# Interleave the score, numerator and denominator matmuls more finely in the cross-attention step loop

A Trainium2 kernel in raw Bass, reviewed for correctness before it was run.

## The reference

~~~python
import numpy as np
import jax
import jax.numpy as jnp
def _softmax(x, axis=-1):
    return jax.nn.softmax(x, axis=axis)
def _gelu(x):
    return jax.nn.gelu(x, approximate=True)
def _silu(x):
    return jax.nn.silu(x)
def _sigmoid(x):
    return jax.nn.sigmoid(x)
def _layernorm(x, axis=-1, eps=1e-05):
    m = jnp.mean(x, axis=axis, keepdims=True)
    v = jnp.var(x, axis=axis, keepdims=True)
    return (x - m) / jnp.sqrt(v + eps)
def _scatter_add(tgt, idx, src, axis=0):
    return tgt.at[idx].add(src)
def _segment_sum(src, seg, n):
    return jax.ops.segment_sum(src, seg, n)
kernel_name = 'mk_decoder_postln_d1_seqx_r2_44c2c3'
def setup_inputs(seed: int=0):
    np.random.seed(seed)
    _w = jnp.asarray
    def _rec_inputs():
        import jax
        import jax.numpy as jnp
        _rk = jax.random.key(seed)
        x = -0.0002928 + 1 * jax.random.normal(jax.random.fold_in(_rk, 1), (2, 1024, 512), jnp.float32)
        _lenS = 1024 - jax.random.randint(jax.random.fold_in(_rk, 7), (2,), 0, max(1, 1024 // 4) + 1, jnp.int32)
        _lenS2 = 2048 - jax.random.randint(jax.random.fold_in(_rk, 8), (2,), 0, max(1, 2048 // 4) + 1, jnp.int32)
        _ctx_1024P = jax.random.normal(jax.random.fold_in(_rk, 11), (2, 16, 512), jnp.float32)
        _ctx_1024c = jax.random.dirichlet(jax.random.fold_in(_rk, 511), 0.3 * jnp.ones((16,), jnp.float32), (2, 2048))
        _ctx_1024t = jnp.einsum('bsk,bkd->bsd', _ctx_1024c, _ctx_1024P)
        _ctx_1024t = _ctx_1024t * jax.lax.rsqrt(jnp.mean(jnp.square(_ctx_1024t)) + 1e-12) * 0.953939
        ctx_1024 = -1.39393e-06 + 0.999914 * (_ctx_1024t + 0.3 * jax.random.normal(jax.random.fold_in(_rk, 611), (2, 2048, 512), jnp.float32))
        return (x, ctx_1024)
    x, ctx_1024 = _rec_inputs()
    def _L0_attn_setup():
        import jax, jax.numpy as jnp
        import numpy as np
        B, T, C = (4, 2048, 512)
        H = 16
        D = C // H
        W_SCALE = 0.02
        key = jax.random.key(seed)
        ks = jax.random.split(key, 9)
        inp = {'x': jax.random.normal(ks[0], (B, T, C), dtype=jnp.float32)}
        for i, nm in enumerate(['q', 'k', 'v', 'o']):
            inp[f'W{nm}'] = jax.random.normal(ks[1 + i], (C, C), dtype=jnp.float32) * W_SCALE
            inp[f'b{nm}'] = jnp.zeros((C,), dtype=jnp.float32)
        return inp
    _L0_attn_all = _L0_attn_setup()
    _L0_attn_in = {k: v for k, v in _L0_attn_all.items() if k in ('Wq', 'bq', 'Wk', 'bk', 'Wv', 'bv', 'Wo', 'bo')}
    del _L0_attn_all
    def _L0_xattn_setup():
        import jax, jax.numpy as jnp
        import numpy as np
        DIM = 512
        HEADS = 16
        HEAD_DIM = DIM // HEADS
        SCALE = HEAD_DIM ** (-0.5)
        key = jax.random.key(seed)
        ks = jax.random.split(key, 7)
        b, n = (2, 1024)
        x1 = jax.random.normal(ks[0], (b, n, DIM), dtype=jnp.float32)
        x2 = jax.random.normal(ks[1], (b, n, DIM), dtype=jnp.float32)
        s = DIM ** (-0.5)
        wq = jax.random.normal(ks[2], (DIM, DIM), dtype=jnp.float32) * s
        wk = jax.random.normal(ks[3], (DIM, DIM), dtype=jnp.float32) * s
        wv = jax.random.normal(ks[4], (DIM, DIM), dtype=jnp.float32) * s
        wo = jax.random.normal(ks[5], (DIM, DIM), dtype=jnp.float32) * s
        bo = jax.random.normal(ks[6], (DIM,), dtype=jnp.float32) * 0.01
        return {'x1': x1, 'x2': x2, 'wq': wq, 'wk': wk, 'wv': wv, 'wo': wo, 'bo': bo}
    _L0_xattn_all = _L0_xattn_setup()
    _L0_xattn_in = {k: v for k, v in _L0_xattn_all.items() if k in ('wq', 'wk', 'wv', 'wo', 'bo')}
    del _L0_xattn_all
    def _L0_ffn_setup():
        import math
        import jax, jax.numpy as jnp
        import numpy as np
        E = 8
        K = 2
        CF = 1.25
        D = 512
        F = 1024
        B, S = (4, 1024)
        key = jax.random.key(seed)
        ks = jax.random.split(key, 8)
        sd = 1.0 / math.sqrt(D)
        sf = 1.0 / math.sqrt(F)
        return {'x': jax.random.normal(ks[0], (B, S, D), jnp.float32), 'router_w': jax.random.normal(ks[1], (D, E), jnp.float32) * sd, 'router_b': jnp.zeros((E,), jnp.float32), 'w1': jax.random.normal(ks[2], (E, D, F), jnp.float32) * sd, 'b1': jax.random.normal(ks[3], (E, F), jnp.float32) * 0.01, 'w2': jax.random.normal(ks[4], (E, F, D), jnp.float32) * sf, 'b2': jax.random.normal(ks[5], (E, D), jnp.float32) * 0.01}
    _L0_ffn_all = _L0_ffn_setup()
    _L0_ffn_in = {k: v for k, v in _L0_ffn_all.items() if k in ('router_w', 'router_b', 'w1', 'b1', 'w2', 'b2')}
    del _L0_ffn_all
    return {'x': x, 'ctx_1024': ctx_1024, 'L0_attn_Wq': _L0_attn_in['Wq'], 'L0_attn_bq': _L0_attn_in['bq'], 'L0_attn_Wk': _L0_attn_in['Wk'], 'L0_attn_bk': _L0_attn_in['bk'], 'L0_attn_Wv': _L0_attn_in['Wv'], 'L0_attn_bv': _L0_attn_in['bv'], 'L0_attn_Wo': _L0_attn_in['Wo'], 'L0_attn_bo': _L0_attn_in['bo'], 'L0_xattn_wq': _L0_xattn_in['wq'], 'L0_xattn_wk': _L0_xattn_in['wk'], 'L0_xattn_wv': _L0_xattn_in['wv'], 'L0_xattn_wo': _L0_xattn_in['wo'], 'L0_xattn_bo': _L0_xattn_in['bo'], 'L0_ffn_router_w': _L0_ffn_in['router_w'], 'L0_ffn_router_b': _L0_ffn_in['router_b'], 'L0_ffn_w1': _L0_ffn_in['w1'], 'L0_ffn_b1': _L0_ffn_in['b1'], 'L0_ffn_w2': _L0_ffn_in['w2'], 'L0_ffn_b2': _L0_ffn_in['b2']}
def reference(x, ctx_1024, L0_attn_Wq, L0_attn_bq, L0_attn_Wk, L0_attn_bk, L0_attn_Wv, L0_attn_bv, L0_attn_Wo, L0_attn_bo, L0_xattn_wq, L0_xattn_wk, L0_xattn_wv, L0_xattn_wo, L0_xattn_bo, L0_ffn_router_w, L0_ffn_router_b, L0_ffn_w1, L0_ffn_b1, L0_ffn_w2, L0_ffn_b2):
    import jax
    import jax.numpy as jnp
    def _L0_attn_ref(x, Wq, bq, Wk, bk, Wv, bv, Wo, bo):
        import jax, jax.numpy as jnp
        import numpy as np
        B, T, C = (4, 2048, 512)
        H = 16
        D = C // H
        W_SCALE = 0.02
        Bx, Tx, Cx = x.shape
        q = (x @ Wq.T + bq).reshape(Bx, Tx, H, D)
        k = (x @ Wk.T + bk).reshape(Bx, Tx, H, D)
        v = (x @ Wv.T + bv).reshape(Bx, Tx, H, D)
        q = jax.nn.elu(q) + 1.0
        k = jax.nn.elu(k) + 1.0
        kv = jnp.einsum('bthd,bthe->bhde', k, v)
        denom = jnp.einsum('bthd,bhd->bth', q, k.sum(axis=1))
        num = jnp.einsum('bthd,bhde->bthe', q, kv)
        out = num / jnp.clip(denom, 1e-06, None)[..., None]
        out = out.reshape(Bx, Tx, Cx)
        return out @ Wo.T + bo
    def _L0_xattn_ref(x1, x2, wq, wk, wv, wo, bo):
        import jax, jax.numpy as jnp
        import numpy as np
        DIM = 512
        HEADS = 16
        HEAD_DIM = DIM // HEADS
        SCALE = HEAD_DIM ** (-0.5)
        b, n, _ = x1.shape
        m = x2.shape[1]
        q = (x1 @ wq.T).reshape(b, n, HEADS, HEAD_DIM).transpose(0, 2, 1, 3)
        k = (x2 @ wk.T).reshape(b, m, HEADS, HEAD_DIM).transpose(0, 2, 1, 3)
        v = (x2 @ wv.T).reshape(b, m, HEADS, HEAD_DIM).transpose(0, 2, 1, 3)
        dots = jnp.einsum('bhnd,bhmd->bhnm', q, k) * SCALE
        attn = jax.nn.softmax(dots, axis=-1)
        out = jnp.einsum('bhnm,bhmd->bhnd', attn, v)
        out = out.transpose(0, 2, 1, 3).reshape(b, n, DIM)
        return out @ wo.T + bo
    def _L0_ffn_ref(x, router_w, router_b, w1, b1, w2, b2):
        import math
        import jax, jax.numpy as jnp
        import numpy as np
        E = 8
        K = 2
        CF = 1.25
        D = 512
        F = 1024
        B, S = (4, 1024)
        b, s, d = x.shape
        xf = x.reshape(-1, d)
        T = b * s
        A = T * K
        cap = max(1, int(math.ceil(CF * A / E)))
        logits = xf @ router_w + router_b
        probs = jax.nn.softmax(logits, axis=-1)
        topk_p, topk_i = jax.lax.top_k(probs, K)
        topk_p = topk_p / jnp.clip(topk_p.sum(-1, keepdims=True), 1e-09)
        a_tok = jnp.repeat(jnp.arange(T), K)
        a_exp = topk_i.reshape(-1)
        a_w = topk_p.reshape(-1)
        order = jnp.argsort(a_exp)
        se, st, sw = (a_exp[order], a_tok[order], a_w[order])
        counts = jnp.bincount(se, length=E)
        starts = jnp.cumsum(counts) - counts
        rank = jnp.arange(A) - starts[se]
        keep = rank < cap
        slot = jnp.where(keep, se * cap + rank, E * cap)
        buf = jnp.zeros((E * cap + 1, d), x.dtype).at[slot].set(xf[st])
        buf = buf[:-1].reshape(E, cap, d)
        h = jax.nn.gelu(jnp.einsum('ecd,edf->ecf', buf, w1) + b1[:, None, :], approximate=False)
        eo = jnp.einsum('ecf,efd->ecd', h, w2) + b2[:, None, :]
        eo_flat = jnp.concatenate([eo.reshape(E * cap, d), jnp.zeros((1, d), x.dtype)], axis=0)
        w = jnp.where(keep, sw, 0.0)[:, None]
        out = jnp.zeros_like(xf).at[st].add(eo_flat[slot] * w)
        return out.reshape(b, s, d)
    x = _layernorm(x + _L0_attn_ref(x, L0_attn_Wq, L0_attn_bq, L0_attn_Wk, L0_attn_bk, L0_attn_Wv, L0_attn_bv, L0_attn_Wo, L0_attn_bo), axis=-1)
    x = _layernorm(x + _L0_xattn_ref(x, ctx_1024, L0_xattn_wq, L0_xattn_wk, L0_xattn_wv, L0_xattn_wo, L0_xattn_bo), axis=-1)
    x = _layernorm(x + _L0_ffn_ref(x, L0_ffn_router_w, L0_ffn_router_b, L0_ffn_w1, L0_ffn_b1, L0_ffn_w2, L0_ffn_b2), axis=-1)
    return x
_drawn_inputs = setup_inputs
def setup_inputs(seed=0):
    import zlib
    import numpy as np
    out = dict(_drawn_inputs(seed))
    spreads = {'L0_attn_bq': (0.0, 0.8),
     'L0_attn_bk': (0.0, 0.8),
     'L0_attn_bv': (0.0, 0.1),
     'L0_attn_bo': (0.0, 0.1),
     'L0_ffn_router_b': (0.0, 0.1)}
    factors = {'L0_attn_Wq': 8.0, 'L0_attn_Wk': 5.138, 'L0_ffn_b1': 8.0, 'L0_ffn_b2': 8.0}
    for name, (base, spread) in spreads.items():
        noise = np.random.default_rng([zlib.crc32(name.encode()), seed]).standard_normal(out[name].shape)
        drawn = base * np.exp(spread * noise) if base else spread * noise
        out[name] = jnp.asarray(drawn.astype(out[name].dtype))
    for name, factor in factors.items():
        out[name] = (out[name] * factor).astype(out[name].dtype)
    return out
~~~

## The kernel before

This version passed the check below.

Parts that the change does not touch are left out, as marked.

~~~python
import numpy as np
from contextlib import ExitStack
import concourse.bass as bass
from concourse import mybir
F32 = mybir.dt.float32
F32R = mybir.dt.float32r
I32 = mybir.dt.int32
U32 = mybir.dt.uint32
ALU = mybir.AluOpType
ACT = mybir.ActivationFunctionType
AX = mybir.AxisListType
P = 128
B, T, M, D = 2, 1024, 2048, 512
H, DH = 16, 32
HG = P // DH
NG = H // HG
NC = D // P
NT = T // P
NTOK = B * T
MT = M // P
HALF = 512
NH = T // HALF
E, F, TOPK = 8, 1024, 2
NF = F // P
CAP = -(-5 * NTOK * TOPK // (4 * E))
NS = CAP // P
SLOTS = E * CAP
SCALE = float(DH) ** -0.5
EPS = 1e-5
STK = 3 * DH
SHIFT = 2
RSQRT_MAGIC = 0x5F3759DF
class Engine:
# ... lines 34 to 45 left out
    def run(self, fn, *args, **kw):
        self.count += 1
        self.queue.append((fn, args, kw, self.sem, 1))
        return (self.sem, self.count)
    def then(self, fn, *args, **kw):
        if self.count:
            self.wait((self.sem, self.count))
        return self.run(fn, *args, **kw)
    def dma(self, stream, out, in_, **kw):
        stream.count += 16
        self.queue.append((self.handle.dma_start, (out, in_), kw, stream.sem, 16))
        return (stream.sem, stream.count)
    def indirect(self, stream, **kw):
        stream.count += 16
        self.queue.append((self.handle.indirect_dma_start, (), kw, stream.sem, 16))
        return (stream.sem, stream.count)
    def last(self):
        return (self.sem, self.count) if self.count else None
    def emit(self):
        for fn, args, kw, sem, by in self.queue:
# ... lines 66 to 71 left out
class Stream:
    def __init__(self, sem):
        self.sem, self.count = sem, 0
    def all(self):
        return (self.sem, self.count) if self.count else None
def program(nc, t):
    ctx = ExitStack()
    with ctx:
        def sem(name):
            return ctx.enter_context(nc.semaphore(name))
# ... lines 82 to 88 left out
        def stream(name):
            streams.append(Stream(sem(name)))
            return streams[-1]
        def streams_of(name, n):
            return [stream(f"{name}{i}") for i in range(n)]
        def sb(scope, name, shape, dt=F32):
            return scope.enter_context(nc.sbuf_tensor(name, shape, dt))
        V, S, G = nc.vector, nc.scalar, nc.gpsimd
        q_parts = nc.dram_tensor("q_parts", (B, H, 2, DH, T), F32).ap()
        k_parts = nc.dram_tensor("k_parts", (B, H, 2, DH, M), F32).ap()
        v_rows = nc.dram_tensor("v_rows", (B, NG, P, MT, P), F32).ap()
        x1_rows = nc.dram_tensor("x1_rows", (NTOK, D), F32).ap()
        x2_rows = nc.dram_tensor("x2_rows", (NTOK + P, D), F32).ap()
        y_rows = nc.dram_tensor("y_rows", (NTOK + P, D), F32).ap()
        slot_table = nc.dram_tensor("slot_table", (SLOTS + P, 2), I32).ap()
        pairs = [ctx.enter_context(nc.psum_tensor(f"banks{2 * i}", [P, 2, HALF], F32)) for i in range(4)]
        bank_free = [None] * 8
        def bank(i):
            return pairs[i // 2][:, i % 2, :]
        def accumulate(out, operands, start=True, stop=True):
            for n, (lhsT, rhs) in enumerate(operands):
                first, last = start and n == 0, stop and n == len(operands) - 1
                issue = pe.run if n == len(operands) - 1 else pe.quiet
                done = issue(nc.tensor.matmul, out, lhsT, rhs, start=first, stop=last)
            return done
        identity = sb(ctx, "identity", [P, P])
        same_head = sb(ctx, "same_head", [P, P])
# ... lines 116 to 139 left out
        def rsqrt_of_variances(n):
# ... lines 141 to 145 left out
            for _ in range(4):
                dve.then(V.tensor_tensor, b, y, y, ALU.mult)
                dve.then(V.tensor_tensor, b, b, a, ALU.mult)
                done = dve.then(V.scalar_tensor_tensor, y, b, 1.5, y, ALU.add, ALU.mult)
            return done
        def tile_statistics(row, n):
            dve.then(V.bn_stats, stats[:, :], row)
            return dve.then(V.bn_aggr, mean_var[:, n, :], stats[:, :])
        def normalise(out, row, n):
            return dve.run(V.tensor_scalar, out, row, mean_var[:, n, 0:1], rs_y[:, n:n + 1],
                           ALU.subtract, ALU.mult)
        def join(*extra):
# ... lines 158 to 163 left out
        with ExitStack() as scope:
# ... lines 165 to 187 left out
            def load_weight(name, src):
                return sp.dma(w_in[name], weights[name][:, :, :], t[src].rearrange("(c p) n -> p c n", p=P))
            ready = {}
            xt_ready = [None] * B
# ... lines 192 to 207 left out
            def next_bank():
                nonlocal turn
                i = turn % 8
                turn += 1
                pe.wait(bank_free[i])
                return i
            exp_free = [None, None]
            for b in range(B):
# ... lines 216 to 245 left out
                for g in range(NG):
# ... lines 247 to 252 left out
                    kv_ready = bank_free[i] = dve.run(V.tensor_scalar, kv[:, g, P:P + HG], head_of[:, :],
                                                      bank(i)[:, P:P + 1], None, ALU.mult)
                for h in range(NH):
                    for g in range(NG):
                        s = g % 2
# ... lines 258 to 347 left out
        with ExitStack() as scope:
# ... lines 349 to 361 left out
            def load_ctx(n):
                if n < len(chunks):
                    b, mc = chunks[n]
                    sp.wait(ctx_free[n % 2])
# ... lines 366 to 399 left out
        with ExitStack() as scope:
            k_stack = [sb(scope, f"k_stack{i}", [P, HG, M], F32R) for i in range(2)]
            q_stack = [sb(scope, f"q_stack{i}", [P, HG, T], F32R) for i in range(2)]
            v_grp = [sb(scope, f"v_grp{i}", [P, MT, P]) for i in range(2)]
            NP = 4
            probs = [sb(scope, f"probs{i}", [P, HG, HALF]) for i in range(NP)]
            heads_t = sb(scope, "heads_t", [P, NG, T])
            xwo = sb(scope, "xwo_t", [P, NC, D])
# ... lines 408 to 427 left out
            KCH = M // HALF
            k_in = [streams_of(f"k_in{i}_", KCH) for i in range(2)]
            q_in = [streams_of(f"q_in{i}_", NH) for i in range(2)]
            shift_in = streams_of("shift_in", 2)
            v_in = streams_of("v_in", 2)
# ... lines 433 to 436 left out
            pe.wait(*one_rows)
            def load_k(n, c, free=None):
                if n >= len(groups):
                    return
                b, g = groups[n]
                src = k_parts[b, g * HG:(g + 1) * HG, :, :, c * HALF:(c + 1) * HALF]
# ... lines 443 to 445 left out
                k_ready[n, c] = sp.dma(k_in[n % 2][c], dst[2 * DH:STK], src[:, 0].rearrange("j r m -> r j m"))
            def load_q(n, h, free=None):
                if n >= len(groups):
                    return
                b, g = groups[n]
                src = q_parts[b, g * HG:(g + 1) * HG, :, :, h * HALF:(h + 1) * HALF]
# ... lines 452 to 455 left out
            def load_v(n, free=None):
                if n >= len(groups):
                    return
                b, g = groups[n]
                sp.wait(free)
                v_ready[n] = sp.dma(v_in[n % 2], v_grp[n % 2][:, :, :], v_rows[b, g])
            NUM, DEN = 6, 7
            class Ring:
                def __init__(self, *banks):
                    self.banks, self.turn = banks, 0
                def __call__(self):
                    i = self.banks[self.turn % len(self.banks)]
                    self.turn += 1
                    pe.wait(bank_free[i])
                    return i
            next_score_bank, next_s_bank = Ring(0, 1, 2), Ring(3, 4, 5)
            def max_pass(n):
# ... lines 473 to 485 left out
            def shift_pass(n):
# ... lines 487 to 493 left out
                pe.wait(parts_ready)
                for h in range(NH):
                    i = next_s_bank()
                    for q in range(HALF // P):
                        nt = h * (HALF // P) + q
                        done = accumulate(bank(i)[0:SHIFT * HG, q * P:(q + 1) * P],
                                          [(max_parts[:, nt, :, :].rearrange("p l j -> p (l j)"), identity[:, :])])
                    act.wait(done, shift_in[(n - 1) % 2].all())
                    rows = bank_free[i] = act.run(S.activation, shift_rows[:, h * HALF:(h + 1) * HALF],
                                                  bank(i)[0:SHIFT * HG, :], ACT.Copy)
                shift_taken[0] = done
                sp.wait(rows, q_free[n % 2])
                for part in range(SHIFT):
                    shift_ready[n] = sp.dma(shift_in[n % 2], q_stack[n % 2][STK + part:STK + part + 1, :, :].bitcast(F32),
                                            shift_rows[part * HG:(part + 1) * HG, :].bitcast(F32))
            q_free = [None, None]
            probs_free = [None] * NP
            probs_turn = 0
            heads_free = None
            xwo_ready = sp.dma(xwo_in, xwo[:, :, :], t["xwo_t"].rearrange("(c p) n -> p c n", p=P))
            xwo_ready = sp.dma(xwo_in, xbo_row[:, :], t["L0_xattn_bo"].partition_broadcast(P))
            for n in range(2):
                for h in range(NH):
                    load_q(n, h)
                for c in range(KCH):
                    load_k(n, c)
                load_v(n)
            for _ in max_pass(0):
                pass
            shift_pass(0)
            def project_rows(b):
                sp.wait(x2_out.all(), dve.last())
                y_ready = sp.dma(y_in, y_nat[:, :, :], x1_rows[b * T:(b + 1) * T, :]
                                 .rearrange("(n p) d -> p n d", p=P))
                pool.wait(y_ready, xwo_ready)
                for n in range(NT):
                    yb = pool.run(G.tensor_tensor, y_nat[:, n, :], y_nat[:, n, :], xbo_row[:, :], ALU.add)
                pe.wait(heads_ready, xwo_ready)
                for n in range(NT):
                    i = next_s_bank()
                    done = accumulate(bank(i), [(heads_t[:, g, n * P:(n + 1) * P], xwo[:, g, :])
                                                for g in range(NG)])
                    dve.wait(done, yb)
                    bank_free[i] = dve.run(V.tensor_tensor, y_nat[:, n, :], bank(i), y_nat[:, n, :], ALU.add)
                    tile_statistics(y_nat[:, n, :], n)
                heads_done = done
                dve.wait(rsqrt_of_variances(NT))
                logit_bank = DEN
                pe.wait(bank_free[DEN])
                x2t_free = [None, None]
                for n in range(NT):
                    x2_ready = normalise(y_nat[:, n, :], y_nat[:, n, :], n)
                    pe.wait(x2_ready)
                    i = next_s_bank()
                    for c in range(NC):
                        issue = pe.run if c == NC - 1 else pe.quiet
                        done = issue(nc.tensor.transpose, bank(i)[:, c * P:(c + 1) * P],
                                     y_nat[:, n, c * P:(c + 1) * P], identity[:, :])
                    act.wait(done, x2t_free[n % 2])
                    xt = bank_free[i] = act.run(S.activation, x2_t[n % 2][:, :, :].rearrange("p c n -> p (c n)"),
                                                bank(i), ACT.Copy)
                    pe.wait(xt)
                    x2t_free[n % 2] = logits_done = accumulate(
                        bank(logit_bank)[:, n * E:(n + 1) * E],
                        [(x2_t[n % 2][:, c, :], router_w[:, c, :]) for c in range(NC)])
                sp.wait(x2_ready)
                for rows in (x2_rows, y_rows):
                    sp.dma(x2_out, rows[b * T:(b + 1) * T, :].rearrange("(n p) d -> p n d", p=P), y_nat[:, :, :])
                def per_tile(x):
                    return x[:, :].unsqueeze(2).to_broadcast([P, NT, E])
                def per_expert(x):
                    return x[:, :].unsqueeze(1).to_broadcast([P, NT, E])
                def third(x, k):
                    return x[:, :, k:k + 1].to_broadcast([P, NT, E])
                dve.wait(logits_done)
                bank_free[DEN] = dve.then(V.tensor_tensor, lg[:, :, :],
                                          bank(DEN)[:, 0:NT * E].rearrange("p (n e) -> p n e", n=NT),
                                          per_expert(router_bias), ALU.add)
                dve.then(V.reduce_max, col["max"][:, :], lg[:, :, :], AX.X)
                lg_ready = dve.then(V.tensor_tensor, lg[:, :, :], lg[:, :, :], per_tile(col["max"]), ALU.subtract)
                act.wait(lg_ready)
                ex_ready = act.run(S.activation, ex8[:, :, :], lg[:, :, :], ACT.Exp)
                dve.wait(ex_ready)
                dve.then(V.reduce_sum, col["sum"][:, :], ex8[:, :, :], AX.X)
                dve.then(V.reciprocal, col["r"][:, :], col["sum"][:, :])
                pr_ready = dve.then(V.tensor_tensor, pr[:, :, :], ex8[:, :, :], per_tile(col["r"]), ALU.mult)
                dve.wait(pr_ready)
                for n in range(NT):
                    top_done = dve.run(V.max, top8[:, n, :], pr[:, n, :])
                dve.wait(top_done)
                for n in range(NT):
                    dve.run(V.max_index, idx8[:, n, :], top8[:, n, :], pr[:, n, :])
                dve.then(V.tensor_copy, idxf[:, :, :], idx8[:, :, :])
                dve.then(V.tensor_tensor, oh0[:, :, :], per_expert(expert_no), third(idxf, 0), ALU.is_equal)
                dve.then(V.tensor_tensor, oh1[:, :, :], per_expert(expert_no), third(idxf, 1), ALU.is_equal)
                ms_ready = dve.then(V.tensor_tensor, ms[:, :, :], oh0[:, :, :], oh1[:, :, :], ALU.add)
                pe.wait(ms_ready, bank_free[DEN])
                for n in range(NT):
                    k = (b * NT + n) % 2
                    pe.wait(dve.last())
                    ranks_done = accumulate(bank(DEN)[:, n * E:(n + 1) * E],
                                            [(earlier[:, :], ms[:, n, :]), (ones[:, :], before[k][:, :])])
                    dve.wait(ranks_done)
                    dve.then(V.tensor_tensor, before[1 - k][:, :], before[k][:, :], ms[:, n, :], ALU.add)
                rank = bank(DEN)[:, 0:NT * E].rearrange("p (n e) -> p n e", n=NT)
                dve.wait(ranks_done)
                dve.then(V.tensor_scalar, kp[:, :, :], rank, float(CAP), None, ALU.is_lt)
                bank_free[DEN] = dve.then(V.tensor_tensor, sv[:, :, :], rank, per_expert(expert_base), ALU.add)
                dve.then(V.tensor_tensor, col["s"][:, :], top8[:, :, 0], top8[:, :, 1], ALU.add)
                dve.then(V.tensor_scalar, col["s"][:, :], col["s"][:, :], 1e-9, None, ALU.max)
                dve.then(V.reciprocal, col["r"][:, :], col["s"][:, :])
                tiles = slice(b * NT, (b + 1) * NT)
                for k, oh in enumerate((oh0, oh1)):
                    dve.then(V.tensor_tensor, tmp[:, :, :], oh[:, :, :], sv[:, :, :], ALU.mult)
                    dve.then(V.reduce_sum, col["slot"][:, :], tmp[:, :, :], AX.X)
                    dve.then(V.tensor_tensor, tmp[:, :, :], oh[:, :, :], kp[:, :, :], ALU.mult)
                    dve.then(V.reduce_sum, col["k"][:, :], tmp[:, :, :], AX.X)
                    dve.then(V.tensor_scalar, col["slot"][:, :], col["slot"][:, :], dump_slot[:, :], None,
                             ALU.subtract)
                    dve.then(V.tensor_tensor, col["slot"][:, :], col["slot"][:, :], col["k"][:, :], ALU.mult)
                    dve.then(V.tensor_scalar, col["slot"][:, :], col["slot"][:, :], dump_slot[:, :], None, ALU.add)
                    dve.then(V.tensor_copy, slot_i[:, tiles, k], col["slot"][:, :])
                    dve.then(V.tensor_tensor, entry[:, tiles, k, 1].bitcast(F32), top8[:, :, k], col["r"][:, :],
                             ALU.mult)
                    entry_ready = dve.then(V.tensor_copy, entry[:, tiles, k, 0], token_id[:, tiles])
                pool.wait(entry_ready, scratch_init.all())
                for n in range(b * NT, (b + 1) * NT):
                    for k in range(TOPK):
                        pool.wait(table_out.all())
                        pool.indirect(table_out, out=slot_table,
                                      out_offset=bass.IndirectOffsetOnAxis(ap=slot_i[:, n, k:k + 1], axis=0),
                                      in_=entry[:, n, k, :], in_offset=None)
                return heads_done
            divisions = []
            PIECE = HALF // 8
            def divide(pieces):
                nonlocal heads_ready
                for _ in range(min(pieces, len(divisions))):
                    copied, g, h, q = divisions.pop(0)
                    dve.wait(copied, heads_free)
                    cols = slice(q * PIECE, (q + 1) * PIECE)
                    dve.run(V.reciprocal, den_c[:, cols], den_c[:, cols])
                    heads_ready = dve.then(V.tensor_tensor, heads_t[:, g, h * HALF + q * PIECE:h * HALF + (q + 1) * PIECE],
                                           num_c[:, cols], den_c[:, cols], ALU.mult)
            pending = []
            clock = 0
            def denominators(until):
                while pending and pending[0][0] <= until:
                    _, q, summed, mt, g, h = pending.pop(0)
                    pe.wait(summed)
                    if mt == 1:
                        pe.wait(bank_free[DEN])
                    for j in range(HG):
                        den_done = accumulate(bank(DEN)[j * DH:(j + 1) * DH, :],
                                              [(ones[:, 0:DH], probs[q][:, j, :])],
                                              start=mt == 1, stop=mt == MT - 1)
                    probs_free[q] = (den_done,)
                    if mt == MT - 1:
                        act.wait(den_done, heads_ready)
                        bank_free[DEN] = copied = act.run(S.activation, den_c[:, :], bank(DEN), ACT.Copy)
                        divisions.extend((copied, g, h, q) for q in range(HALF // PIECE))
            heads_ready = None
            for n, (b, g) in enumerate(groups):
                ks, qs, vs = k_stack[n % 2], q_stack[n % 2], v_grp[n % 2]
                ahead = max_pass(n + 1) if n + 1 < len(groups) else None
                todo = KCH * NT * HG if ahead else 0
                steps = [(h, mt) for h in range(NH) for mt in range(MT)]
                FIRST, LAST = 0, 28
                issued = 0
                allowed = 0
                def maxima(count=1):
                    nonlocal issued, ahead
                    while ahead and count and issued < allowed:
                        next(ahead)
                        issued += 1
                        count -= 1
                    if ahead and issued == todo:
                        for _ in ahead:
                            pass
                        shift_pass(n + 1)
                        ahead = None
                def scores(h, mt):
                    nonlocal probs_turn
                    p = probs_turn % NP
                    probs_turn += 1
                    pe.wait(k_ready[n, mt * P // HALF], q_ready[n, h], shift_ready[n])
                    act.wait(*(probs_free[p] or ()))
                    for j in range(HG):
                        i = next_score_bank()
                        done = accumulate(bank(i), [(ks[0:STK + SHIFT, j, mt * P:(mt + 1) * P],
                                                     qs[0:STK + SHIFT, j, h * HALF:(h + 1) * HALF])])
                        act.wait(done)
                        exp_done = bank_free[i] = act.run(S.activation, probs[p][:, j, :], bank(i), ACT.Exp,
                                                          scale=SCALE)
                        if j % 2:
                            maxima()
                    return p, exp_done, done
                current = scores(*steps[0])
                for s, (h, mt) in enumerate(steps):
                    p, exp_done, _ = current
                    denominators(clock)
                    if ahead:
                        allowed = min(todo, -(-todo * (s + 1 - FIRST) // (LAST - FIRST)))
                    if s + 1 < len(steps):
                        following = scores(*steps[s + 1])
                        h2, mt2 = steps[s + 1]
                        if h2 == NH - 1 and mt2 % (HALF // P) == HALF // P - 1:
                            load_k(n + 2, mt2 * P // HALF, following[2])
                    if s == MT - 1:
                        load_q(n + 2, 0, following[2])
                    pe.wait(exp_done, v_ready[n])
                    if mt == 0:
                        pe.wait(bank_free[NUM])
                    for j in range(HG):
                        num_done = accumulate(bank(NUM)[j * DH:(j + 1) * DH, :],
                                              [(vs[:, mt, j * DH:(j + 1) * DH], probs[p][:, j, :])],
                                              start=mt == 0, stop=mt == MT - 1)
                    maxima(2)
                    if mt % 2 == 0:
                        even = p, num_done
                    else:
                        pool.wait(exp_done, even[1])
                        summed = pool.run(G.tensor_tensor, probs[even[0]][:, :, :], probs[even[0]][:, :, :],
                                          probs[p][:, :, :], ALU.add)
                        probs_free[p] = (num_done, summed)
                        pending.append((clock + 2, even[0], summed, mt, g, h))
                    maxima(2)
                    divide(1)
                    if mt == MT - 1:
                        divide(len(divisions))
                        act.wait(num_done, heads_ready)
                        bank_free[NUM] = act.run(S.activation, num_c[:, :], bank(NUM), ACT.Copy)
                    clock += 1
                    current = following
                q_free[n % 2] = current[2]
                load_q(n + 2, 1, current[2])
                load_v(n + 2, num_done)
                if g == NG - 1:
                    denominators(clock + 3)
                    divide(len(divisions))
                    heads_free = project_rows(b)
            join()
        y_add, out_done = stream("y_add"), streams_of("out_done", 2)
        with ExitStack() as scope:
            w1s = [sb(scope, f"w1s{i}", [P, NC, F]) for i in range(2)]
            w2s = [sb(scope, f"w2s{i}", [P, NF, D]) for i in range(2)]
            b2s = [sb(scope, f"b2s{i}", [P, D]) for i in range(2)]
            b1c = sb(scope, "b1c", [P, E, NF])
            table = sb(scope, "table", [P, E * NS, 2], I32)
            tok = sb(scope, "tok", [P, E * NS], U32)
            xg = [sb(scope, f"xg{i}", [P, D]) for i in range(2 * NS)]
            xe_t = [sb(scope, f"xe_t{i}", [P, NC, CAP]) for i in range(2)]
            hid_t = sb(scope, "hid_t", [P, NF, CAP])
            eo = [sb(scope, f"eo{i}", [P, D]) for i in range(3)]
            w_in = streams_of("we_in", 2)
            b1_in, table_in = stream("b1_in"), stream("table_in")
            xg_in = streams_of("xg_in", 2 * NS)
            w_ready, xg_ready = {}, {}
            w_free = [None, None]
            def load_expert(e):
                if e < E:
                    sp.wait(*(w_free[e % 2] or ()))
                    sp.dma(w_in[e % 2], w1s[e % 2][:, :, :], t["L0_ffn_w1"][e].rearrange("(c p) f -> p c f", p=P))
                    sp.dma(w_in[e % 2], w2s[e % 2][:, :, :], t["L0_ffn_w2"][e].rearrange("(c p) d -> p c d", p=P))
                    w_ready[e] = sp.dma(w_in[e % 2], b2s[e % 2][:, :], t["L0_ffn_b2"][e].partition_broadcast(P))
            table_ready = sp.dma(table_in, table[:, :, :].rearrange("p (e i) w -> p e i w", e=E),
                                 slot_table[0:SLOTS, :].rearrange("(e p i) w -> p e i w", p=P, i=NS))
            b1_ready = sp.dma(b1_in, b1c[:, :, :], t["b1_cols"])
            load_expert(0)
            load_expert(1)
            dve.wait(table_ready)
            tok_ready = dve.run(V.tensor_copy, tok[:, :], table[:, :, 0])
            pool.wait(tok_ready)
            act.wait(b1_ready)
            xg_free = [None] * (2 * NS)
            def gather(e):
                if e < E:
                    for i in range(NS):
                        s = (e % 2) * NS + i
                        pool.wait(xg_free[s])
                        xg_ready[e, i] = pool.indirect(
                            xg_in[s], out=xg[s][:, :], out_offset=None, in_=x2_rows,
                            in_offset=bass.IndirectOffsetOnAxis(ap=tok[:, e * NS + i:e * NS + i + 1], axis=0))
            TB, HB, OB = (4, 5), (0, 1), (6, 7)
            t_turn = 0
            xe_ready = {}
            def transposes(e):
                nonlocal t_turn
                if e >= E:
                    return
                for i in range(NS):
                    s = (e % 2) * NS + i
                    k = TB[t_turn % 2]
                    t_turn += 1
                    pe.wait(xg_ready[e, i], bank_free[k])
                    for c in range(NC):
                        issue = pe.run if c == NC - 1 else pe.quiet
                        done = issue(nc.tensor.transpose, bank(k)[:, c * P:(c + 1) * P],
                                     xg[s][:, c * P:(c + 1) * P], identity[:, :])
                    xg_free[s] = done
                    dve.wait(done)
                    xe_ready[e] = bank_free[k] = dve.run(V.tensor_copy, xe_t[e % 2][:, :, i * P:(i + 1) * P],
                                                         bank(k).rearrange("p (c n) -> p c n", c=NC))
            gather(0)
            gather(1)
            transposes(0)
            eo_turn = 0
            eo_free = [None] * 3
            HC = CAP // 2
            for e in range(E):
                xe, w1e, w2e = xe_t[e % 2], w1s[e % 2], w2s[e % 2]
                pe.wait(w_ready[e], xe_ready[e])
                for f in range(NF):
                    pr_ = HB[f % 2]
                    pe.wait(bank_free[2 * pr_])
                    for c in range(NC):
                        for h in range(2):
                            issue = pe.run if (c, h) == (NC - 1, 1) else pe.quiet
                            done = issue(nc.tensor.matmul, pairs[pr_][:, h, 0:HC], w1e[:, c, f * P:(f + 1) * P],
                                         xe[:, c, h * HC:(h + 1) * HC], start=c == 0, stop=c == NC - 1)
                    act.wait(done)
                    hid_ready = bank_free[2 * pr_] = bank_free[2 * pr_ + 1] = act.run(
                        S.activation, hid_t[:, f, :].rearrange("p (h n) -> p h n", h=2), pairs[pr_][:, :, 0:HC],
                        ACT.Gelu, bias=b1c[:, e, f:f + 1])
                gather(e + 2)
                transposes(e + 1)
                pe.wait(hid_ready)
                for i in range(NS):
                    k = OB[i % 2]
                    pe.wait(bank_free[k])
                    done = accumulate(bank(k), [(hid_t[:, f, i * P:(i + 1) * P], w2e[:, f, :]) for f in range(NF)])
                    s = eo_turn % 3
                    eo_turn += 1
                    dve.wait(done, w_ready[e], eo_free[s])
                    bank_free[k] = dve.run(V.tensor_tensor, eo[s][:, :], bank(k), b2s[e % 2][:, :], ALU.add)
                    eo_ready = dve.then(V.tensor_scalar, eo[s][:, :], eo[s][:, :],
                                        table[:, e * NS + i, 1:2].bitcast(F32), None, ALU.mult)
                    pool.wait(eo_ready, y_add.all())
                    eo_free[s] = pool.indirect(
                        y_add, out=y_rows, in_=eo[s][:, :], in_offset=None, compute_op=ALU.add,
                        out_offset=bass.IndirectOffsetOnAxis(ap=tok[:, e * NS + i:e * NS + i + 1], axis=0))
                w_free[e % 2] = (done, eo_ready)
                act.wait(done)
                load_expert(e + 2)
            added = y_add.all()
            join()
        with ExitStack() as scope:
            yf = sb(scope, "y_final", [P, B * NT, D])
            y_in2 = streams_of("yf_in", 4)
            Q4 = B * NT // 4
            for q in range(4):
                rows = y_rows[q * Q4 * P:(q + 1) * Q4 * P, :].rearrange("(n p) d -> p n d", p=P)
                sp.wait(added)
                sp.dma(y_in2[q], yf[:, q * Q4:(q + 1) * Q4, :], rows)
            out_flat = t["out"].rearrange("b s d -> (b s) d")
            for q in range(4):
                dve.wait(y_in2[q].all())
                for n in range(Q4):
                    dve.then(V.bn_stats, stats[:, :], yf[:, q * Q4 + n, :])
                    dve.then(V.bn_aggr, mean_var[:, n, :], stats[:, :])
                dve.wait(rsqrt_of_variances(Q4))
                for n in range(Q4):
                    done = normalise(yf[:, q * Q4 + n, :], yf[:, q * Q4 + n, :], n)
                act.wait(done)
                act.dma(out_done[q % 2], out_flat[q * Q4 * P:(q + 1) * Q4 * P, :].rearrange("(n p) d -> p n d", p=P),
                        yf[:, q * Q4:(q + 1) * Q4, :])
            act.wait(*[s.all() for s in streams])
        block = ctx.enter_context(nc.Block())
        @block.tensor
        def _(_eng):
            pe.emit()
        @block.vector
        def _(_eng):
            dve.emit()
        @block.scalar
        def _(_eng):
            act.emit()
        @block.gpsimd
        def _(_eng):
            pool.emit()
        @block.sync
        def _(_eng):
            sp.emit()
def kernel(**inputs):
    import concourse.bacc as _bacc
    from concourse.bass_utils import run_bass_kernel_spmd as _run
    arrays = {n: np.ascontiguousarray(inputs[n]) for n in (
        "x", "L0_attn_bk", "L0_attn_bv", "L0_attn_bo", "L0_xattn_bo", "L0_ffn_router_w",
        "L0_ffn_router_b", "L0_ffn_w1", "L0_ffn_w2", "L0_ffn_b2")}
    arrays["x_t"] = np.ascontiguousarray(np.transpose(inputs["x"], (0, 2, 1)))
    arrays["ctx_t"] = np.ascontiguousarray(np.transpose(inputs["ctx_1024"], (0, 2, 1)))
    arrays["bq_cols"] = np.ascontiguousarray(np.reshape(inputs["L0_attn_bq"], (NG, P)).transpose(1, 0))
    arrays["b1_cols"] = np.ascontiguousarray(np.reshape(inputs["L0_ffn_b1"], (E, NF, P)).transpose(2, 0, 1))
    for short, name in (("wq_t", "L0_attn_Wq"), ("wk_t", "L0_attn_Wk"), ("wv_t", "L0_attn_Wv"),
                        ("wo_t", "L0_attn_Wo"), ("xwq_t", "L0_xattn_wq"), ("xwk_t", "L0_xattn_wk"),
                        ("xwv_t", "L0_xattn_wv"), ("xwo_t", "L0_xattn_wo")):
        arrays[short] = np.ascontiguousarray(np.transpose(inputs[name], (1, 0)))
    lane, f32 = np.arange(P), np.float32
    arrays["identity"] = np.eye(P, dtype=f32)
    arrays["same_head"] = (lane[:, None] // DH == lane[None, :] // DH).astype(f32)
    arrays["head_of"] = (lane[:, None] // DH == np.arange(HG)[None, :]).astype(f32)
    arrays["earlier"] = (lane[:, None] < lane[None, :]).astype(f32)
    arrays["ones"] = np.ones((P, P), f32)
    arrays["zeros"] = np.zeros((P, D), f32)
    arrays["expert_no"] = np.tile(np.arange(E, dtype=f32), (P, 1))
    arrays["expert_base"] = np.tile(np.arange(E, dtype=f32) * CAP, (P, 1))
# ... lines 900 to 902 left out
    init[:SLOTS, 0] = NTOK + np.tile(np.repeat(lane, NS), E)
# ... lines 904 to 906 left out
    for name, a in arrays.items():
        t[name] = nc.dram_tensor(f"in_{name}", a.shape, mybir.dt.from_np(a.dtype), kind="ExternalInput").ap()
        ins[f"in_{name}"] = a
    t["out"] = nc.dram_tensor("out_0", (B, T, D), F32, kind="ExternalOutput").ap()
    program(nc, t)
    r = _run(nc, [ins], core_ids=[0])
    return r.results[0]["out_0"]
~~~

## The change

The change splits each step's four score matmuls into two halves and issues the current step's numerator matmuls between them, so that the TensorEngine has work while the ScalarEngine's exps free the three score banks. The probability slot is now chosen once per step by `next_probs()` and passed to both halves. The denominator matmuls move to the end of the step, behind the second half of the scores, and the row-maximum work for the next group is spread over the new gaps.

~~~diff
--- before.py
+++ after.py
@@ -671,53 +671,56 @@
                         for _ in ahead:
                             pass
                         shift_pass(n + 1)
                         ahead = None
-                def scores(h, mt):
-                    nonlocal probs_turn
-                    p = probs_turn % NP
-                    probs_turn += 1
+                def scores(h, mt, p, heads):
                     pe.wait(k_ready[n, mt * P // HALF], q_ready[n, h], shift_ready[n])
                     act.wait(*(probs_free[p] or ()))
-                    for j in range(HG):
+                    for j in heads:
                         i = next_score_bank()
                         done = accumulate(bank(i), [(ks[0:STK + SHIFT, j, mt * P:(mt + 1) * P],
                                                      qs[0:STK + SHIFT, j, h * HALF:(h + 1) * HALF])])
                         act.wait(done)
                         exp_done = bank_free[i] = act.run(S.activation, probs[p][:, j, :], bank(i), ACT.Exp,
                                                           scale=SCALE)
-                        if j % 2:
-                            maxima()
+                    maxima()
                     return p, exp_done, done
-                current = scores(*steps[0])
+                def next_probs():
+                    nonlocal probs_turn
+                    probs_turn += 1
+                    return (probs_turn - 1) % NP
+                current = scores(*steps[0], next_probs(), range(HG))
                 for s, (h, mt) in enumerate(steps):
                     p, exp_done, _ = current
-                    denominators(clock)
                     if ahead:
                         allowed = min(todo, -(-todo * (s + 1 - FIRST) // (LAST - FIRST)))
                     if s + 1 < len(steps):
-                        following = scores(*steps[s + 1])
-                        h2, mt2 = steps[s + 1]
-                        if h2 == NH - 1 and mt2 % (HALF // P) == HALF // P - 1:
-                            load_k(n + 2, mt2 * P // HALF, following[2])
-                    if s == MT - 1:
-                        load_q(n + 2, 0, following[2])
+                        p_next = next_probs()
+                        scores(*steps[s + 1], p_next, range(HG // 2))
                     pe.wait(exp_done, v_ready[n])
                     if mt == 0:
                         pe.wait(bank_free[NUM])
                     for j in range(HG):
                         num_done = accumulate(bank(NUM)[j * DH:(j + 1) * DH, :],
                                               [(vs[:, mt, j * DH:(j + 1) * DH], probs[p][:, j, :])],
                                               start=mt == 0, stop=mt == MT - 1)
-                    maxima(2)
+                    maxima()
+                    if s + 1 < len(steps):
+                        following = scores(*steps[s + 1], p_next, range(HG // 2, HG))
+                        h2, mt2 = steps[s + 1]
+                        if h2 == NH - 1 and mt2 % (HALF // P) == HALF // P - 1:
+                            load_k(n + 2, mt2 * P // HALF, following[2])
+                    if s == MT - 1:
+                        load_q(n + 2, 0, following[2])
                     if mt % 2 == 0:
                         even = p, num_done
                     else:
                         pool.wait(exp_done, even[1])
                         summed = pool.run(G.tensor_tensor, probs[even[0]][:, :, :], probs[even[0]][:, :, :],
                                           probs[p][:, :, :], ALU.add)
                         probs_free[p] = (num_done, summed)
                         pending.append((clock + 2, even[0], summed, mt, g, h))
+                    denominators(clock)
                     maxima(2)
                     divide(1)
                     if mt == MT - 1:
                         divide(len(divisions))
~~~

## The check

The check is the build for the chip, then a run in the instruction-level simulator with its race detector on. The run must end, and the outputs must be finite and agree with the reference within bounds. The ways it can end:

A. it passes
B. a data race: two accesses to the same memory (SBUF, PSUM or DRAM) that nothing orders, a PSUM bank conflict among them
C. a semaphore race: a wait that different increments can meet, or an increment or clear that is not ordered with a wait and can change what the wait sees
D. deadlock or hang: instructions wait on each other for ever, whether the build finds the cycle, the simulator stops, or the run times out
E. NaN or inf turns up in an output or on the way
F. wrong values: finite, but they differ from the reference by more than the check allows
G. a read of memory that was never written or still holds another tile's data, or an access out of bounds
H. the build refuses the kernel: no space, an operand or instruction that the hardware rules do not allow, or a check of the builder such as low-precision accumulation
I. the chip stops the program with an error

## The review, before the run

**`probs[4]` reuse (highest risk).** ACT writes a slot through the exps. PE reads it in the numerator matmuls. For each pair of steps, Pool adds the odd slot into the even slot, and PE reads the even slot again in `denominators`. An odd slot is released by `probs_free[p] = (num_done, summed)`. An even slot is released only by `probs_free[q] = (den_done,)`, which is set when `denominators` issues that pair's matmuls. `scores` reads `probs_free[p]` at the moment its code is traced, so the release must be recorded before the next user of the slot is traced.

Group 0, where `clock == s`:
- Steps 0 and 1 use slots 0 and 1. Iteration 1 appends `(clock + 2, even[0], ...)`, which is due at clock 3 for slot 0.
- Iteration 2: `denominators(2)` does nothing, since 3 > 2.
- Iteration 3: `p_next` is 0, for step 4. Both `scores(*steps[4], 0, ...)` calls are traced first, and `denominators(clock)` with clock 3 comes after them.

In the old code `denominators(clock)` opened iteration 3, so step 4 found `den_done` in `probs_free[0]`. Now `act.wait(*(probs_free[p] or ()))` sees `None`. In later rounds it sees the `den_done` of the slot's previous use, which orders nothing about the current contents. The due time is still `clock + 2`, and `NP` is still 4. Every even slot from step 4 on is affected, except step 0 of a later group, whose scores are traced after the previous group's last `denominators`.

Search for another ordering:
- Pool's in-place add on slot 0 signals `summed`. PE waits for it only in `denominators`, after the step 4 scores. ACT waits for it only through slot 1's `probs_free`, at step 5. ACT's step 4 writes and Pool's read and write of slot 0 are therefore unordered.
- PE's denominator reads of slot 0 follow the step 4 score matmuls in PE's queue. The three-bank score ring makes head 3 wait for head 0's exp (turns 19 and 16 share bank 1), so head 0's overwrite comes before the denominator read. Exps of heads 1 to 3 have no order against the reads of `probs[q][:, j, :]`.

This is a data race. Without a detector, the denominator would sum step 4's probabilities in place of the pair 0+1, which is finite and wrong. A cycle does not arise, because the denominators wait only on work traced earlier: exps, numerators, Pool adds and, at `mt == 1`, the previous reader of bank DEN.

**Odd slots.** They are released in iteration s and next traced in iteration s+3. Safe.

**Exp to numerator.** `current` carries the second half's `exp_done`. ACT counts in order, so it covers the first half too. Safe.

**Score banks 0–2.** `next_score_bank()` still waits on `bank_free[i]`, which every exp updates. Safe.

**NUM and DEN banks.** The NUM start wait and the copy at `mt == MT - 1` are kept. DEN pairs are handled first in, first out, the `mt == 1` wait on `bank_free[DEN]` remains, and `denominators(clock + 3)` drains before `project_rows`. Safe.

**Divisions.** The `den_c` copy still precedes `divide(1)` in the same iteration and waits on `heads_ready`. Eight pieces finish well before the next copy. Safe.

**Maxima.** There are 128 calls over 28 steps, at most 5 newly allowed per step. The body offers 1+1+1+2 = 5, so all are issued by s = 27 and `shift_pass` is reached. Safe.

**K and Q reloads.** `load_k` and `load_q` use `following[2]` from the second half, the last reader of that step. Safe.

**Shapes and dtypes.** `range(2)` and `range(2, 4)` cover each head once, operands are unchanged, and `p_next` and `following` are defined wherever they are read. Safe.

The least trusted place is the new position of `denominators(clock)` against `probs_free` for even slots.

Chances: A 3%, B 89%, C 1%, D 2%, E 1%, F 3%, G 1%, H 0%, I 0%.

Forecast: B

## The result

The version failed with a data race.

~~~text
RaceCondition: Single-core race (core 0)
WRITE(probs0) without proper synchronization with prior op WRITE(probs0) which is Pool instruction #36, but this WRITE is only synchronized with Pool instructions through #35.
Prior Instruction I-15737 :  PL TensorTensor wait:S[pe_done]>=395 out=[dt.float32@probs0_set:[[2048, 128], [1, 2048]]] in=[dt.float32@probs0_set:[[2048, 128], [1, 2048]], dt.float32@probs1_set:[[2048, 128], [1, 2048]]] op=AluOpType.add  update:S[pool_done]++1
Current Instruction I-13196 : ACT Activation wait:S[pe_done]>=427 out=[dt.float32@probs0_set:[[2048, 128], [1, 512]]] in=[dt.float32@banks0_set+512:[[1024, 128], [1, 512]], 0, 0.1767766952966369, 0] func=ActivationFunctionType.Exp  update:S[act_done]++1
~~~

## The repair

A later version passed the same check. Against the failing version:

~~~diff
--- before.py
+++ after.py
@@ -685,18 +685,20 @@
                     maxima()
                     return p, exp_done, done
                 def next_probs():
                     nonlocal probs_turn
                     probs_turn += 1
                     return (probs_turn - 1) % NP
                 current = scores(*steps[0], next_probs(), range(HG))
                 for s, (h, mt) in enumerate(steps):
                     p, exp_done, _ = current
+                    denominators(clock)
+                    maxima()
                     if ahead:
                         allowed = min(todo, -(-todo * (s + 1 - FIRST) // (LAST - FIRST)))
                     if s + 1 < len(steps):
                         p_next = next_probs()
                         scores(*steps[s + 1], p_next, range(HG // 2))
                     pe.wait(exp_done, v_ready[n])
                     if mt == 0:
                         pe.wait(bank_free[NUM])
                     for j in range(HG):
@@ -713,19 +715,18 @@
                         load_q(n + 2, 0, following[2])
                     if mt % 2 == 0:
                         even = p, num_done
                     else:
                         pool.wait(exp_done, even[1])
                         summed = pool.run(G.tensor_tensor, probs[even[0]][:, :, :], probs[even[0]][:, :, :],
                                           probs[p][:, :, :], ALU.add)
                         probs_free[p] = (num_done, summed)
                         pending.append((clock + 2, even[0], summed, mt, g, h))
-                    denominators(clock)
                     maxima(2)
                     divide(1)
                     if mt == MT - 1:
                         divide(len(divisions))
                         act.wait(num_done, heads_ready)
                         bank_free[NUM] = act.run(S.activation, num_c[:, :], bank(NUM), ACT.Copy)
                     clock += 1
                     current = following
                 q_free[n % 2] = current[2]
~~~

## Which parts matter

Each of these was run through the same check:

- only the part of the repair at lines 694 to 694 (from `if ahead:`) of the failing version: passed the check
- only the part of the repair at lines 722 to 722 (from `denominators(clock)`) of the failing version: failed with a data race, as before

## Why

**The fault.** The change moved `denominators(clock)` from the top of the step loop to below both `scores(*steps[s + 1], p_next, ...)` calls. That call is what records the release of an even probability slot, with `probs_free[q] = (den_done,)`. `scores` reads the release while it is traced, in `act.wait(*(probs_free[p] or ()))`. With `NP = 4` and pairs due at `clock + 2`, the release falls due in the very iteration that traces the slot's next user, step 0 of a later group apart.

In group 0, `clock == s`:
- Iteration 1 issues Pool's add of slot 1 into slot 0 and appends the pair, due at clock 3.
- Iteration 3 traces the step 4 scores into slot 0. `probs_free[0]` is still `None`, so the exp carries no wait for Pool or for the denominator matmuls.
- Only after that does `denominators(3)` set `probs_free[0]`.

ACT learns of that add through slot 1's `probs_free`, which holds `summed`, and waits for it at step 5, one step too late. In later rounds the stale `den_done` of the slot's previous use stands in for `None`. ACT is then one Pool add behind at each affected step.

**The message.** It names two writes of `probs0`: Pool's in-place add, #36, and an exp synchronised only through #35. The exp writes the first 512 columns, which is head 0. It reads the second half of `banks0`, which is bank 1.

The numbers fit step 4 of group 0:
- Head 0 of step 4 is turn 16 of the score ring, and 16 mod 3 = 1.
- Pool waits for `pe_done` 395, the last numerator matmul of step 0. The exp waits for 427, which is 32 later.
- In between come 11 score and 8 numerator completions (19), and 4 + 5 + 4 = 13 `maxima` steps, since `allowed` is 5, 10 and 14 in iterations 0, 1 and 2.

This count assumes that a `maxima` step is one counted PE instruction and that `max_pass` takes no score bank. Its body is left out above.

**The repair.** The added `denominators(clock)` at the top of the iteration removes the race. In iteration 3 it issues the denominator matmuls for slot 0 and sets `probs_free[0]` before step 4 is traced. The exps then wait for `den_done`. Those matmuls wait for `summed`, so one wait orders the exp after both Pool's add and PE's reads. Slot 2 follows the same pattern: it is added in iteration 3, released at the top of iteration 5, and traced for step 6 after that. This is a real ordering, so it cures the fault and does not merely quiet the detector.

The runs of parts agree. The addition before `if ahead:` passed alone, with the late call still in place. After the early call, the late one finds nothing due, because new entries are due two clocks on. Removing the late call alone failed as before: no even slot's release is then recorded inside the step loop. The removal is tidying.

The added `maxima()` was in the same passing part, so no run separates it. By reading, it issues nothing: each iteration's other calls offer five and at most five are newly allowed in it, so `issued` already equals `allowed`, or `ahead` is `None`, at the top. A version with `denominators(clock)` at the top and no extra `maxima()` was not run.

**Not settled.** The tool message names one race, so the unordered PE reads of the even slot and the later trips rest on the code alone.

## On a chip

It would do harm. The Trainium skill, "Trainium Architecture — The Big Picture", says that the engines run in parallel and synchronise only through semaphores, and none orders this exp after Pool's add. By the code, head 3's score matmul waits for head 0's exp through the three-bank ring and precedes the denominator matmuls in PE's queue, so step 4's exp has written head 0's part of the slot before the denominator matmuls read it, whatever the timing; this was not run on a chip.

## The review in hindsight

The review was right. The step that decided it was to follow `probs_free[0]` in trace order: "`act.wait(*(probs_free[p] or ()))` sees `None`", because both `scores` calls are traced before `denominators(clock)` in iteration 3. Its closing search then found that ACT waits for that add only "through slot 1's `probs_free`, at step 5". That is the one missing Pool instruction the tool reports.

Two details are loose. "Every even slot from step 4 on is affected, except step 0 of a later group" omits another exception. After `denominators(clock + 3)` drains the queue before `project_rows`, step 2 of the next group also finds a current `den_done`.

The remark that "the denominator would sum step 4's probabilities in place of the pair 0+1" is one outcome. If Pool's add lands after the exp, head 0 holds step 4's values plus step 1's, and step 4's numerator may read that too.

## What to carry to other kernels

When releases are recorded in a variable while the program is traced, moving the call that records one past the code that reads it silently drops the wait or leaves a stale one. For every slot, write down the iteration that records its release and the iteration that traces its next user, and check the order of the two lines inside that iteration. Here four slots and a delay of two clocks left no slack, so the order of two calls in one loop body decided the result.
